# A change to a kernel

A Trainium2 kernel in Tile for eight cores. Each change is traced through the code before it is run; then its result is given, and at the end why.

## The inputs

From the reference program:

~~~python
kernel_name = 'mk_prb_d1_jaxref_r8_7c9216'
~~~

The reference program's inputs, by name, type and shape, before any split over the cores:

~~~text
L0_attn_x: bfloat16 [1, 2048, 256]
L0_attn_Wqkv: bfloat16 [768, 256]
L0_attn_Wout: bfloat16 [256, 256]
L0_ffn_gate_w: bfloat16 [32, 256]
L0_ffn_w11: bfloat16 [32, 128, 256]
L0_ffn_w33: bfloat16 [32, 128, 256]
L0_ffn_w22: bfloat16 [32, 256, 128]
L0_ffn_sw1: bfloat16 [256, 256]
L0_ffn_sw2: bfloat16 [256, 256]
L0_ffn_sw3: bfloat16 [256, 256]
~~~

## The kernel

This version passes the check below. Lines that stand in the diff are not repeated here, as marked.

~~~python
import ml_dtypes
import numpy as np
import concourse.bass as bass
from concourse import mybir
G8 = [list(range(8))]
BF = mybir.dt.bfloat16
F32 = mybir.dt.float32
ALU = mybir.AluOpType
ACTF = mybir.ActivationFunctionType
SH = ("core_a", "core_b", "hbm")
def input_shard_spec():
    return {
        "L0_attn_x": (None, SH, None),
        "L0_attn_Wout": (None, SH),
        "L0_ffn_w11": (SH, None, None),
        "L0_ffn_w33": (SH, None, None),
        "L0_ffn_w22": (SH, None, None),
        "L0_ffn_sw1": (SH, None),
        "L0_ffn_sw3": (SH, None),
        "L0_ffn_sw2": (None, SH),
    }
def _tables():
    inv = 1.0 / 10000.0 ** (np.arange(0, 16, 2, dtype=np.float32) / 16)
    pos = np.arange(2048, dtype=np.float32)
    ang = np.outer(pos, inv)
    ang = np.concatenate([ang, ang], axis=-1)
    cos, sin = np.cos(ang).T, np.sin(ang).T
    sin = sin * np.where(np.arange(16) % 2 == 0, -1.0, 1.0)[:, None]
    rope = np.stack([cos, sin], axis=1).reshape(16, 2, 8, 256).transpose(2, 0, 1, 3)
# ... lines 30 to 35 stand in the diff
    x, out = ins["L0_attn_x"], outs[0]
    small_np, rope_np = _tables()
    small_d = nc.inline_tensor(small_np, name="small_tab")
    rope_d = nc.inline_tensor(rope_np, name="rope_tab")
    cT_all = nc.dram_tensor("cT_all", [4, 2048], BF)
    m_d = nc.dram_tensor("m_d", [2, 16, 128], BF)
    from contextlib import ExitStack
    from itertools import count
    uid = count()
    ET = mybir.EngineType
    with ExitStack() as es:
        sb = es.enter_context(tc.sbuf_pool(name="sb", bufs=1))
        wk = es.enter_context(tc.sbuf_pool(name="wk", bufs=4))
        pp = es.enter_context(tc.sbuf_pool(name="pp", bufs=6))
        psS = es.enter_context(tc.psum_pool(name="psS", bufs=2))
        psA = es.enter_context(tc.psum_pool(name="psA", bufs=1))
        psG = es.enter_context(tc.psum_pool(name="psG", bufs=3))
        es.enter_context(tc.manual_schedule(engines={ET.PE, ET.Activation, ET.DVE, ET.Pool, ET.SP}))
        x_own = sb.tile([128, 2, 256], BF, name="x_own")
        ident_t = sb.tile([128, 128], BF, name="ident")
        ident = ident_t[:]
        wqk = sb.tile([128, 2, 2, 256], BF, name="wqk")
        wa = sb.tile([96, 256], BF, name="wa")
        wv = sb.tile([32, 256], BF, name="wv")
        wc = sb.tile([128, 2, 64], BF, name="wc")
        w11 = sb.tile([128, 4, 256], BF, name="w11")
        w33 = sb.tile([128, 4, 256], BF, name="w33")
        w22 = sb.tile([128, 4, 2, 128], BF, name="w22")
        rope = sb.tile([128, 2, 256], BF, name="rope")
        wqk_d = ins["L0_attn_Wqkv"].rearrange("(a s h d) c -> a s d h c", a=3, h=2, d=16)
        nc.sync.dma_start(out=x_own[:], in_=x[0].rearrange("(n p) d -> p n d", p=128))
        nc.scalar.dma_start(out=ident, in_=small_d[:, :])
        for a in (1, 0):
            for h in range(2):
                nc.sync.dma_start(out=wqk[:, a, h, :], in_=wqk_d[a, :, :, h, :])
        nc.scalar.dma_start(out=wa[64:96], in_=ins["L0_ffn_gate_w"][:, :])
        pid = nc.sync.partition_id()
        nc.sync.dma_start(out=rope[:], in_=rope_d[bass.ds(pid, 1)].rearrange("o p (a f) -> (o p) a f", a=2))
# ... lines 74 to 82 stand in the diff
        Wst = sb.tile([128, 256], BF, name="Wst")
        ones = sb.tile([128, 128], BF, name="ones")
        nc.vector.memset(ones[:], 1.0)
        Vaug = sb.tile([128, 16, 2, 17], BF, name="Vaug")
# ... lines 87 to 95 stand in the diff
            nc.vector.bn_stats(out=st[:, n, :], in_=x_own[:, n, :])
        for n in range(2):
            nc.vector.bn_aggr(out=mv[:, n, :], in_=st[:, n, :])
        veps = sb.tile([128, 2], F32, name="veps")
        nc.vector.tensor_scalar(veps[:], mv[:, :, 1], 1e-5, None, ALU.add)
        negm = sb.tile([128, 2], F32, name="negm")
# ... lines 102 to 110 stand in the diff
                xn[:, n, :], x_own[:, n, :], mv[:, n, 0:1], rstd[:, n : n + 1], ALU.subtract, ALU.mult
            )
        tpr = psA.tile([128, 2, 256], BF, name="tpr", tag="A")
        for k in range(2):
            for n in range(2):
                nc.tensor.transpose(tpr[:, k, n * 128 : n * 128 + 128], x_own[:, n, k * 128 : k * 128 + 128], ident)
        xT_own = sb.tile([128, 2, 256], BF, name="xT_own")
# ... lines 118 to 153 stand in the diff
            cp = wk.tile([128, 2, 256], BF, name="cp", tag="cp", bufs=2)
# ... lines 155 to 172 stand in the diff
        waT = sb.tile([128, 2, 96], BF, name="waT")
        nc.scalar.copy(waT[:], tpa[:])
        lg = psA.tile([128, 3, 32], F32, name="lg", tag="A")
        for n in range(2):
            for k in range(2):
                nc.tensor.matmul(lg[:, n, :], xT_own[:, k, n * 128 : n * 128 + 128], waT[:, k, 64:96], start=k == 0, stop=k == 1)
        for k in range(2):
            nc.tensor.matmul(lg[:, 2, :], ones[:], waT[:, k, 64:96], start=k == 0, stop=k == 1)
        gsum = sb.tile([128, 32], F32, name="gsum")
        nc.vector.tensor_copy(gsum[:], lg[:, 2, :])
        z = sb.tile([128, 2, 32], F32, name="z")
        for n in range(2):
            nc.vector.scalar_tensor_tensor(z[:, n, :], gsum[:], negm[:, n : n + 1], lg[:, n, :], ALU.mult, ALU.add)
        for n in range(2):
            nc.vector.tensor_scalar(z[:, n, :], z[:, n, :], rstd[:, n : n + 1], None, ALU.mult)
        sg = sb.tile([128, 2, 32], F32, name="sg")
        nc.scalar.activation(sg[:], z[:], ACTF.Tanh, scale=0.5)
        gm = sb.tile([128, 2, 8], F32, name="gm")
        nc.vector.tensor_reduce(gm[:], z[:].rearrange("p n (g e) -> p n g e", e=4), mybir.AxisListType.X, ALU.max)
        tpb = psG.tile([128, 2, 32], BF, name="tpb", tag="G")
        for k in range(2):
            nc.tensor.transpose(tpb[:, k, :], wv[:, k * 128 : k * 128 + 128], ident_t[0:32, 0:32])
        WvT = sb.tile([128, 2, 32], BF, name="WvT")
        nc.scalar.copy(WvT[:], tpb[:])
        m8 = sb.tile([128, 2, 8], F32, name="m8")
        pen = sb.tile([128, 2, 8], F32, name="pen")
        zm = sb.tile([128, 2, 32], F32, name="zm")
        m6 = sb.tile([128, 2, 8], F32, name="m6")
        wsel = sb.tile([128, 2, 32], F32, name="wsel")
        wsum = sb.tile([128, 2], F32, name="wsum")
        wrec = sb.tile([128, 2], F32, name="wrec")
        cw = sb.tile([128, 2, 32], BF, name="cw")
        for n in range(2):
            nc.vector.max(out=m8[:, n, :], in_=gm[:, n, :])
        for n in range(2):
            nc.vector.tensor_scalar(pen[:, n, :], gm[:, n, :], m8[:, n, 3:4], -1e30, ALU.is_lt, ALU.mult)
        nc.vector.tensor_tensor(
            zm[:].rearrange("p n (g e) -> p (n g) e", e=4),
            z[:].rearrange("p n (g e) -> p (n g) e", e=4),
            pen[:].rearrange("p n g -> p (n g)").unsqueeze(2).to_broadcast([128, 16, 4]),
            ALU.add,
        )
        for n in range(2):
            nc.vector.max(out=m6[:, n, :], in_=zm[:, n, :])
        nc.vector.tensor_scalar(sg[:], sg[:], 0.5, 0.5, ALU.mult, ALU.add)
        for n in range(2):
            nc.vector.scalar_tensor_tensor(
                wsel[:, n, :], zm[:, n, :], m6[:, n, 5:6], sg[:, n, :], ALU.is_ge, ALU.mult, accum_out=wsum[:, n : n + 1]
            )
        nc.vector.reciprocal(wrec[:], wsum[:])
        for n in range(2):
            nc.vector.tensor_scalar(cw[:, n, :], wsel[:, n, :], wrec[:, n : n + 1], 1.25, ALU.mult, ALU.mult)
        w11T = sb.tile([128, 4, 2, 128], BF, name="w11T")
        w33T = sb.tile([128, 4, 2, 128], BF, name="w33T")
        w22T = sb.tile([128, 4, 256], BF, name="w22T")
        for w, wt, eng in ((w11, w11T, nc.scalar.copy), (w33, w33T, nc.scalar.copy)):
            t8 = psS.tile([128, 4, 2, 128], BF, name="t8", tag="S")
            for e in range(4):
                for k in range(2):
# ... lines 232 to 275 stand in the diff
        nc.vector.tensor_tensor(hs[:], a1s[:], us[:], ALU.mult)
        for j in range(4):
            nc.sync.dma_start(out=stack[32:64, 512 * j : 512 * j + 512], in_=hs[32 * j : 32 * j + 32, :])
        H = sb.tile([128, 4, 2048], BF, name="H")
        def gu(m):
            j, e = m // 4, m % 4
            g = psG.tile([128, 512], F32, name="g", tag="G")
            u = psG.tile([128, 512], F32, name="u", tag="G")
            for k in range(2):
                nc.tensor.matmul(g[:], w11T[:, e, k, :], xch(j, k), start=k == 0, stop=k == 1)
            for k in range(2):
                nc.tensor.matmul(u[:], w33T[:, e, k, :], xch(j, k), start=k == 0, stop=k == 1)
            return m, g, u
        def tanh(un):
            m, g, u = un
            th = wk.tile([128, 512], BF, name="th", tag="th")
            nc.scalar.activation(th[:], g[:], ACTF.Tanh, scale=0.5)
            return m, g, u, th
        def gate(un):
            m, g, u, th = un
            a1 = wk.tile([128, 512], BF, name="a1", tag="a1")
            nc.vector.scalar_tensor_tensor(a1[:], th[:], 1.0, g[:], ALU.add, ALU.mult)
            a2 = wk.tile([128, 512], BF, name="a2", tag="a2")
            nc.vector.tensor_tensor(a2[:], a1[:], u[:], ALU.mult)
            return m, a2
        def hmul(un):
            m, a2 = un
            j, e = m // 4, m % 4
            sl = slice(512 * j, 512 * j + 512)
            nc.gpsimd.tensor_tensor(H[:, e, sl], a2[:], cbc[:, e, sl], ALU.mult)
        def qk(j, kts):
            tiles = []
            for s, kt in enumerate(kts):
                c0 = 128 * max(0, kt - 4 * j)
                S = psS.tile([128, 2, 512], F32, name="S", tag="S")
                tiles.append((kt, c0, S))
            for h in range(2):
                for s, (kt, c0, S) in enumerate(tiles):
                    b = s * 64 + h * 32
                    nc.tensor.matmul(
                        S[:, h, c0:512],
                        KR[b : b + 32, kt * 128 : kt * 128 + 128],
                        QR[b : b + 32, 512 * j + c0 : 512 * j + 512],
                        start=True,
# ... lines 320 to 331 stand in the diff
                        pattern=[[0, 2], [1, 128]],
                        compare_op=ALU.is_ge,
                        fill=0.0,
                        base=0,
                        channel_multiplier=-1,
                    )
                res.append((kt, P))
            return res
        def pv(j, ps, acc):
            for kt, P in ps:
                for qt in range(max(0, kt - 4 * j), 4):
                    for h in range(2):
                        nc.tensor.matmul(
                            acc[:, qt, h, 0:17],
                            P[:, h, qt * 128 : qt * 128 + 128],
                            Vaug[:, kt, h, :],
                            start=kt == 0 and qt == 0 and h == 0,
                            stop=kt == 4 * j + 3 and h == 1,
                            skip_group_check=True,
                        )
        good = sb.tile([128, 4, 4, 2], F32, name="good")
        def norm(j, acc, q0, q1):
            n = q1 - q0
            rec = wk.tile([128, n, 2], F32, name="rec", tag="rec", bufs=2)
            nc.vector.reciprocal(rec[:], acc[:, q0:q1, :, 16])
            on = wk.tile([128, n, 2, 16], BF, name="on", tag="on", bufs=2)
            nc.vector.tensor_tensor(
                on[:].rearrange("p a h d -> p (a h) d"),
                acc[:, q0:q1, :, 0:16].rearrange("p a h d -> p (a h) d"),
                rec[:].rearrange("p a h -> p (a h)").unsqueeze(2).to_broadcast([128, 2 * n, 16]),
                ALU.mult,
            )
            return on
        def check(j, acc, q0, q1):
            ge = wk.tile([128, q1 - q0, 2], F32, name="ge", tag="ge", bufs=2)
            nc.vector.tensor_scalar(ge[:], acc[:, q0:q1, :, 16], SUM_LO, None, ALU.is_ge)
            nc.vector.scalar_tensor_tensor(
                good[:, j, q0:q1], acc[:, q0:q1, :, 16], SUM_HI, ge[:], ALU.is_le, ALU.mult
            )
        def flip(j, on, q0, q1):
            tO = psG.tile([32, 512], BF, name="tO", tag="G")
            n = q1 - q0
            for qt in range(n):
                nc.tensor.transpose(tO[:, qt * 128 : qt * 128 + 128], on[:, qt].rearrange("p h d -> p (h d)"), ident)
            nc.vector.tensor_copy(stack[0:32, 512 * j + 128 * q0 : 512 * j + 128 * q1], tO[:, 0 : 128 * n])
        parts = {}
        def ymoe(t, y, first=True):
            for e in range(4):
                nc.tensor.matmul(
                    y, H[:, e, 128 * t : 128 * t + 128], w22T[:, e, :],
                    start=e == 0 and first, stop=False, skip_group_check=True,
                )
        def part_of(j):
            if j not in parts:
                parts[j] = sb.tile([128, 1024], BF, name=f"part{j}_{next(uid)}")
            return parts[j]
        def yend(t, n, y):
            j = t // 4
            for i in range(n):
                nc.tensor.matmul(
                    y[:, i, :], stack[:, 128 * (t + i) : 128 * (t + i) + 128], Wst[:],
                    start=False, stop=i == n - 1, skip_group_check=True,
                )
            return j, 256 * (t % 4)
        def yout(t, n, y):
            j, c = yend(t, n, y)
            nc.vector.scalar_tensor_tensor(
                part_of(j)[:, c : c + 256 * n],
                x_all[:, t // 2, t % 2 : t % 2 + n].rearrange("p n d -> p (n d)"),
                0.125,
                y[:, 0:n].rearrange("p n d -> p (n d)"),
                ALU.mult,
                ALU.add,
            )
        def ytile(t):
# ... lines 407 to 413 stand in the diff
            red = sb.tile([16, f], BF, name=f"red{j}_{t0}_{next(uid)}")
            fin = sb.tile([128, f], BF, name=f"fin{j}_{t0}_{next(uid)}")
            with tc.collective(replica_groups=G8, shared_outs=[red[:], fin[:]], shared_ins=[pslice], sems=2) as cc:
                inc = cc.remote_dma_broadcast_einops(
                    red[:], pslice, remote_sem=cc.sems[0], reduce="R (S q) f -> S q f", op=ALU.add
                )
                yield
                inc2 = cc.remote_dma_broadcast_einops(fin[:], red[:], remote_sem=cc.sems[1], repeat="R q f -> S (R q) f")
# ... lines 422 to 446 stand in the diff
        flips = []
        exs = []
        ylast = {}
        def ypre(t2):
            ylast[t2] = psG.tile([128, 2, 256], F32, name="yl", tag="G")
            for n in range(2):
                t = 12 + 2 * t2 + n
                nc.tensor.matmul(
                    ylast[t2][:, n, :], ident8[:], x_all[:, t // 2, t % 2, :],
                    start=n == 0, stop=False, skip_group_check=True,
                )
                ymoe(t, ylast[t2][:, n, :], first=False)
        def drain(q):
            while q:
                for _ in q.pop(0):
# ... lines 462 to 467 stand in the diff
            if prev is not None:
                pj, pps, pkt = prev
                if pkt == 1:
                    acc = psA.tile([128, 4, 2, 32], F32, name="acc", tag="A")
                pv(pj, pps, acc)
                if pkt == 4 * pj + 3:
                    done = (pj, 0, 4)
                elif pkt == 13:
                    done = (3, 0, 2)
            ps = expo(j, tiles)
            if un is not None:
                hmul(gate(un))
                un = None
            if done is not None:
                dj, q0, q1 = done
                on = norm(dj, acc, q0, q1)
                check(dj, acc, q0, q1)
                flips.append((gi if dj == 3 else gi + 1, dj, on, q0, q1))
            if flips and flips[0][0] <= gi:
                _, fj, fo, q0, q1 = flips.pop(0)
                flip(fj, fo, q0, q1)
            for t in Y_AT.get(gi, []):
                ytile(t)
                if t % 4 == 3:
                    exs.append(exchange(t // 4))
            if gi == 1:
                with tc.collective(replica_groups=G8, shared_outs=[x_all[:]], sems=1) as cc:
                    inc = cc.remote_dma_broadcast_einops(
                        x_all[:], x_own[:], remote_sem=cc.sems[0], repeat="R p n d -> S p R n d"
                    )
# ... lines 498 to 513 stand in the diff
        nc.vector.tensor_reduce(gmin[:], good[:].rearrange("p a b c -> p (a b c)"), mybir.AxisListType.X, ALU.min)
        flip(3, on, 2, 4)
        gtp = psG.tile([1, 128], BF, name="gtp", tag="G")
        nc.tensor.transpose(gtp[:], gmin[:], ident)
        yend(14, 2, ylast[1])
# ... lines 519 to 552 stand in the diff
        nc.vector.tensor_scalar(flag[:], gm1[:], 0.5, None, ALU.is_lt)
        unsafe = nc.values_load(flag[0:1, 0:1], min_val=0, max_val=1)
        with tc.If(unsafe > 0):
            mneg = sb.tile([128, 128], F32, name="mneg")
            nc.gpsimd.memset(mneg[:], 0.0)
            nc.gpsimd.affine_select(
                mneg[:], mneg[:], pattern=[[-1, 128]], compare_op=ALU.is_ge, fill=-1e30, base=0, channel_multiplier=1
            )
            mall = sb.tile([128, 16, 2, 4], F32, name="mall")
            mrow = sb.tile([128, 2, 16], BF, name="mrow")
            nc.vector.memset(mall[:], -3e38)
            for i in range(16):
                for c in range(i // 4 + 1):
                    w = min(512, 128 * (i + 1) - 512 * c)
                    S = psS.tile([128, 2, 512], F32, name="S", tag="S")
                    for h in range(2):
                        nc.tensor.matmul(
                            S[:, h, 0:w],
                            QR[32 * h : 32 * h + 16, 128 * i : 128 * i + 128],
                            KR[32 * h : 32 * h + 16, 512 * c : 512 * c + w],
                            start=True,
                            stop=True,
                        )
                    if c == i // 4:
                        nc.vector.tensor_tensor(
                            S[:, :, w - 128 : w],
                            S[:, :, w - 128 : w],
                            mneg[:].unsqueeze(1).to_broadcast([128, 2, 128]),
                            ALU.add,
                        )
                    nc.vector.tensor_reduce(mall[:, i, :, c], S[:, :, 0:w], mybir.AxisListType.X, ALU.max)
            nc.vector.tensor_reduce(
                mrow[:].rearrange("p h i -> p i h"), mall[:], mybir.AxisListType.X, ALU.max
            )
            nc.vector.tensor_scalar(mrow[:], mrow[:], -1.0, None, ALU.mult)
            mT = psG.tile([16, 2, 128], BF, name="mT", tag="G")
            for h in range(2):
                nc.tensor.transpose(mT[:, h, :], mrow[:, h, :], ident)
            mTs = sb.tile([16, 2, 128], BF, name="mTs")
            nc.vector.tensor_copy(mTs[:], mT[:])
            nc.sync.dma_start(out=m_d[:, :, :].rearrange("h i q -> i h q"), in_=mTs[:])
            for s in range(2):
                for h in range(2):
                    b = 64 * s + 32 * h + 16
                    nc.sync.dma_start(out=QR[b : b + 1, :], in_=m_d[h : h + 1].rearrange("o i q -> o (i q)"))
            parts.clear()
            for j in range(4):
                acc = psA.tile([128, 4, 2, 32], F32, name="acc", tag="A")
                for i in range(2 * j + 2):
                    kts = [2 * i, 2 * i + 1]
                    pv(j, expo(j, qk(j, kts)), acc)
# ... lines 604 to 608 stand in the diff
~~~

## The check

Each version is built for the chip and then run in the instruction-level simulator with its race detector on. The run must end, and the outputs must be finite and agree with the reference within bounds. A version can fail by a data race, a semaphore race, a deadlock, NaN or inf, wrong values, a read of memory that it has not written, or a refusal by the build. The simulator fills memory that was never written with NaN and refuses most reads of bytes that still belong to an earlier tile. Tile gives a tile its slot at its first write; tiles of one tag take their slots in the order in which the code first writes them, while other ready work may be reordered; a deadlock over slots is found when the kernel is built.

## Change 1, to the kernel above

~~~diff
--- before.py
+++ after.py
@@ -30,6 +30,7 @@
     rope = np.tile(rope.reshape(8, 1, 16, 512), (1, 8, 1, 1)).reshape(8, 128, 512)
     b = ml_dtypes.bfloat16
     return np.eye(128, dtype=np.float32).astype(b), rope.astype(b)
+ONE_PAIR = float(np.frombuffer(b"\x80\x3f\x80\x3f", dtype=np.float32)[0])
 SUM_LO, SUM_HI = 1e-28, 1e30
 def kernel(tc, ins, outs):
     nc = tc.nc
@@ -74,9 +75,6 @@
         nc.sync.dma_start(out=wv[:], in_=ins["L0_attn_Wqkv"][bass.ds(pid * 32 + 512, 32), :])
         nc.sync.dma_start(out=wa[0:32], in_=ins["L0_ffn_sw1"][:, :])
         nc.sync.dma_start(out=wa[32:64], in_=ins["L0_ffn_sw3"][:, :])
-        nc.sync.dma_start(out=w22[:], in_=ins["L0_ffn_w22"].rearrange("e (p two) i -> p e two i", two=2))
-        nc.sync.dma_start(out=wc[:, :, 0:32], in_=ins["L0_attn_Wout"].rearrange("(k p) e -> p k e", p=128))
-        nc.sync.dma_start(out=wc[:, :, 32:64], in_=ins["L0_ffn_sw2"].rearrange("(k p) e -> p k e", p=128))
         mhalf = sb.tile([128, 2], F32, name="mhalf")
         nc.gpsimd.memset(mhalf[:], -0.5)
         stack = sb.tile([128, 2048], BF, name="stack")
@@ -87,9 +85,11 @@
         nc.vector.memset(Vaug[:, :, :, 16:17], 1.0)
         KR = sb.tile([128, 2048], BF, name="KR")
         QR = sb.tile([128, 2048], BF, name="QR")
-        nc.vector.memset(KR[:], 1.0)
+        nc.vector.memset(KR[:].bitcast(F32), ONE_PAIR)
         nc.gpsimd.dma_start(out=w11[:], in_=ins["L0_ffn_w11"].rearrange("e i d -> i e d"))
         nc.gpsimd.dma_start(out=w33[:], in_=ins["L0_ffn_w33"].rearrange("e i d -> i e d"))
+        nc.gpsimd.dma_start(out=w22[:], in_=ins["L0_ffn_w22"].rearrange("e (p two) i -> p e two i", two=2))
+        nc.gpsimd.memset(QR[:].bitcast(F32), 0.0)
         st = sb.tile([128, 2, nc.vector.BN_STATS_DIM], F32, name="st")
         mv = sb.tile([128, 2, 2], F32, name="mv")
         for n in range(2):
@@ -102,9 +102,9 @@
         nc.vector.tensor_scalar(negm[:], mv[:, :, 0], -1.0, None, ALU.mult)
         ident8 = sb.tile([128, 128], BF, name="ident8")
         nc.vector.tensor_scalar(ident8[:], ident, 0.125, None, ALU.mult)
+        sel = sb.tile([128, 16], BF, name="sel")
         rstd = sb.tile([128, 2], F32, name="rstd")
         nc.gpsimd.tensor_tensor(rstd[:], veps[:], mhalf[:], ALU.pow)
-        nc.gpsimd.memset(QR[:], 0.0)
         xn = sb.tile([128, 2, 256], BF, name="xn")
         for n in range(2):
             nc.vector.tensor_scalar(
@@ -118,36 +118,45 @@
         nc.scalar.copy(xT_own[:], tpr[:])
         WT = sb.tile([128, 2, 2, 2, 128], BF, name="WT")
         WS = sb.tile([128, 2, 2, 2, 128], BF, name="WS")
-        for a in (1, 0):
-            tq = psS.tile([128, 2, 2, 128], BF, name="tq", tag="S")
-            for h in range(2):
-                for k in range(2):
-                    nc.tensor.transpose(tq[:, k, h, :], wqk[:, a, h, k * 128 : k * 128 + 128], ident)
-            nc.scalar.copy(WT[:, a], tq[:])
-            sw = WS[:, a].rearrange("p k h (i two) -> p (k h i) two", two=2)
-            sr = tq[:].rearrange("p k h (i two) -> p (k h i) two", two=2)
+        xnT_own = sb.tile([128, 2, 2, 128], BF, name="xnT_own")
+        xnT = sb.tile([128, 2, 8, 2, 128], BF, name="xnT")
+        x_all = sb.tile([128, 8, 2, 256], BF, name="x_all")
+        def wq_half(a, tq, h):
+            for k in range(2):
+                nc.tensor.transpose(tq[:, k, h, :], wqk[:, a, h, k * 128 : k * 128 + 128], ident)
+        def swapped(a, eng):
+            sw, sr = (W[:, a].rearrange("p k h (i two) -> p (k h i) two", two=2) for W in (WS, WT))
             for r in range(2):
-                nc.scalar.copy(sw[:, :, r], sr[:, :, 1 - r])
-        tp = psG.tile([128, 2, 256], BF, name="tpx", tag="G")
-        for k in range(2):
-            for n in range(2):
-                nc.tensor.transpose(tp[:, k, n * 128 : n * 128 + 128], xn[:, n, k * 128 : k * 128 + 128], ident)
-        xnT_own = sb.tile([128, 2, 256], BF, name="xnT_own")
-        nc.vector.tensor_copy(xnT_own[:], tp[:])
-        xnT = sb.tile([128, 8, 2, 256], BF, name="xnT")
-        x_all = sb.tile([128, 8, 2, 256], BF, name="x_all")
-        with tc.collective(replica_groups=G8, shared_outs=[xnT[:]], sems=1) as cc:
-            inc = cc.remote_dma_broadcast_einops(xnT[:], xnT_own[:], remote_sem=cc.sems[0], repeat="R p k t -> S p R k t")
-            cc.wait_inc(cc.sems[0], inc, acquire=[xnT[:]])
+                eng(sw[:, :, r], sr[:, :, 1 - r])
+        def xn_half(n):
+            tp = psG.tile([128, 2, 128], BF, name="tpx", tag="G")
+            for k in range(2):
+                nc.tensor.transpose(tp[:, k, :], xn[:, n, k * 128 : k * 128 + 128], ident)
+            nc.vector.tensor_copy(xnT_own[:, n], tp[:])
+        tq1 = psS.tile([128, 2, 2, 128], BF, name="tq", tag="S")
+        wq_half(1, tq1, 0)
+        xn_half(0)
+        wq_half(1, tq1, 1)
+        xn_half(1)
+        nc.scalar.copy(WT[:, 1], tq1[:])
+        tq0 = psS.tile([128, 2, 2, 128], BF, name="tq", tag="S")
+        wq_half(0, tq0, 0)
+        wq_half(0, tq0, 1)
+        nc.scalar.copy(WT[:, 0], tq0[:])
+        swapped(1, nc.vector.tensor_copy)
+        swapped(0, nc.vector.tensor_copy)
         Kown = sb.tile([128, 2, 256], BF, name="Kown")
         Qown = sb.tile([128, 2, 256], BF, name="Qown")
         for a, dst in ((1, Kown), (0, Qown)):
-            pa = [psS.tile([128, 2, 256], F32, name=f"pa{r}", tag="S") for r in range(2)]
+            if a:
+                pa = [psS.tile([128, 2, 256], F32, name=f"pa{r}", tag="S") for r in range(2)]
+            else:
+                pa = [psG.tile([128, 2, 256], F32, name=f"pb{r}", tag="G") for r in range(2)]
             for r, W in ((0, WT), (1, WS)):
                 for h in range(2):
                     for k in range(2):
                         nc.tensor.matmul(
-                            pa[r][:, h, :], W[:, a, k, h, :], xnT_own[:, k, :], start=k == 0, stop=k == 1
+                            pa[r][:, h, :], W[:, a, k, h, :], xnT_own[:, :, k, :], start=k == 0, stop=k == 1
                         )
             t1 = wk.tile([128, 2, 256], BF, name="t1", tag="rt", bufs=2)
             t2 = wk.tile([128, 2, 256], BF, name="t2", tag="rt2", bufs=2)
@@ -155,18 +164,34 @@
             cb, sb_ = (rope[:, i, :].unsqueeze(1).to_broadcast([128, 2, 256]) for i in range(2))
             nc.scalar.copy(cp[:], pa[0][:])
             nc.vector.tensor_tensor(t1[:], cp[:], cb, ALU.mult)
-            nc.vector.tensor_tensor(t2[:], pa[1][:], sb_, ALU.mult)
+            if a:
+                nc.vector.tensor_tensor(t2[:], pa[1][:], sb_, ALU.mult)
+            else:
+                cp2 = wk.tile([128, 2, 256], BF, name="cp2")
+                nc.scalar.copy(cp2[:], pa[1][:])
+                nc.vector.tensor_tensor(t2[:], cp2[:], sb_, ALU.mult)
             nc.vector.tensor_tensor(dst[:], t1[:], t2[:], ALU.add)
-        with tc.collective(replica_groups=G8, shared_outs=[KR[:], QR[:]], sems=1) as cc:
-            inc = 0
-            for own, dst in ((Kown, KR), (Qown, QR)):
+        with tc.collective(replica_groups=G8, shared_outs=[xnT[:], KR[:], QR[:]], sems=4) as cc:
+            incs = [
+                cc.remote_dma_broadcast_einops(
+                    xnT[:, n], xnT_own[:, n], remote_sem=cc.sems[n], repeat="R p k t -> S p R k t"
+                )
+                for n in range(2)
+            ]
+            for n in range(2):
+                cc.wait_inc(cc.sems[n], incs[n], acquire=[xnT[:, n]])
+            incs = []
+            for i, (own, dst) in enumerate(((Kown, KR), (Qown, QR))):
+                inc = 0
                 for h in range(2):
                     for s in range(2):
                         b = 64 * s + 32 * h
                         inc += cc.remote_dma_broadcast_einops(
-                            dst[b : b + 16, :], own[:, h, :], remote_sem=cc.sems[0], rearrange="R (S d) t -> S d (R t)"
+                            dst[b : b + 16, :], own[:, h, :], remote_sem=cc.sems[2 + i], rearrange="R (S d) t -> S d (R t)"
                         )
-            cc.wait_inc(cc.sems[0], inc, acquire=[KR[:], QR[:]])
+                incs.append(inc)
+            cc.wait_inc(cc.sems[2], incs[0], acquire=[KR[:]])
+            cc.wait_inc(cc.sems[3], incs[1], acquire=[QR[:]])
         tpa = psG.tile([128, 2, 96], BF, name="tpa", tag="G")
         for k in range(2):
             nc.tensor.transpose(tpa[:, k, :], wa[:, k * 128 : k * 128 + 128], ident_t[0:96, 0:96])
@@ -232,44 +257,53 @@
                     nc.tensor.transpose(t8[:, e, k, :], w[:, e, k * 128 : k * 128 + 128], ident)
             eng(wt[:], t8[:])
         def xch(j, k):
-            return xnT[:, 2 * j : 2 * j + 2, k, :]
+            return xnT[:, :, 2 * j : 2 * j + 2, k, :].rearrange("p n r t -> p r n t")
         cbc = sb.tile([128, 4, 2048], BF, name="cbc")
         def load_cbc(j):
             nc.sync.dma_start(
                 out=cbc[:, :, 512 * j : 512 * j + 512],
                 in_=cT_all[:, 512 * j : 512 * j + 512].unsqueeze(0).to_broadcast([128, 4, 512]),
             )
-        vps = psA.tile([128, 16, 32], F32, name="vps", tag="A")
-        for kt in range(16):
-            for k in range(2):
-                nc.tensor.matmul(
-                    vps[:, kt, :],
-                    xnT[:, kt // 2, k, (kt % 2) * 128 : (kt % 2) * 128 + 128],
-                    WvT[:, k, :],
-                    start=k == 0,
-                    stop=k == 1,
-                )
+        t8 = psS.tile([128, 4, 2, 128], BF, name="t8", tag="S")
+        for e in range(4):
+            for k in range(2):
+                nc.tensor.transpose(t8[:, e, k, :], w22[:, e, k, :], ident)
+        nc.scalar.copy(w22T[:].rearrange("p e (d k) -> p e k d", k=2), t8[:])
+        vps = psG.tile([128, 16, 32], F32, name="vps", tag="G")
+        for n in range(2):
+            for r in range(8):
+                for k in range(2):
+                    nc.tensor.matmul(
+                        vps[:, 2 * r + n, :], xnT[:, n, r, k, :], WvT[:, k, :], start=k == 0, stop=k == 1
+                    )
         gs = psG.tile([128, 512], F32, name="gs", tag="G")
         us = psG.tile([128, 512], F32, name="us", tag="G")
         for ps, c0 in ((gs, 0), (us, 32)):
             for k in range(2):
                 for j in range(4):
                     nc.tensor.matmul(ps[32 * j : 32 * j + 32, :], waT[:, k, c0 : c0 + 32], xch(j, k), start=k == 0, stop=k == 1)
-        tpw = psG.tile([32, 256], BF, name="tpw", tag="G")
+        tpw = psS.tile([32, 256], BF, name="tpw", tag="S")
         for n in range(2):
             nc.tensor.transpose(tpw[:, n * 128 : n * 128 + 128], cw[:, n, :], ident)
         cT_own = sb.tile([32, 256], BF, name="cT_own")
         nc.vector.tensor_copy(cT_own[:], tpw[:])
+        nc.vector.tensor_copy(Vaug[:, :, :, 0:16], vps[:].rearrange("p t (h d) -> p t h d", h=2))
         with tc.collective(replica_groups=G8, shared_outs=[cT_all[:, :]], sems=1) as cc:
             inc = cc.remote_dma_broadcast_einops(cT_all[:, :], cT_own[:], remote_sem=cc.sems[0], rearrange="R (S e) t -> S e (R t)")
             cc.wait_inc(cc.sems[0], inc, acquire=[cT_all[:, :]])
-        for j in range(4):
+        load_cbc(0)
+        nc.sync.dma_start(out=wc[:, :, 0:32], in_=ins["L0_attn_Wout"].rearrange("(k p) e -> p k e", p=128))
+        nc.sync.dma_start(out=wc[:, :, 32:64], in_=ins["L0_ffn_sw2"].rearrange("(k p) e -> p k e", p=128))
+        for j in range(1, 4):
             load_cbc(j)
         nc.gpsimd.memset(stack[64:128], 0.0)
         nc.gpsimd.memset(Wst[64:128], 0.0)
+        with nc.allow_low_precision("ones and zeros"):
+            nc.vector.tensor_reduce(
+                sel[:], ident.rearrange("p (r q) -> p q r", r=8), mybir.AxisListType.X, ALU.add
+            )
         ths = wk.tile([128, 512], BF, name="ths", tag="th")
         nc.scalar.activation(ths[:], gs[:], ACTF.Tanh, scale=0.5)
-        nc.vector.tensor_copy(Vaug[:, :, :, 0:16], vps[:].rearrange("p t (h d) -> p t h d", h=2))
         a1s = wk.tile([128, 512], BF, name="a1s", tag="a1")
         nc.vector.scalar_tensor_tensor(a1s[:], ths[:], 1.0, gs[:], ALU.add, ALU.mult)
         hs = sb.tile([128, 512], BF, name="hs")
@@ -320,12 +354,23 @@
                         stop=True,
                     )
             return tiles
+        tri = sb.tile([128, 128], BF, name="tri")
+        nc.gpsimd.affine_select(
+            tri[:], ones[:], pattern=[[1, 128]], compare_op=ALU.is_ge, fill=0.0, base=0, channel_multiplier=-1
+        )
         def expo(j, tiles):
             res = []
             for kt, c0, S in tiles:
                 P = pp.tile([128, 2, 512], BF, name="P", tag="P")
                 nc.scalar.activation(P[:, :, c0:512], S[:, :, c0:512], ACTF.Exp, scale=0.25)
-                if kt >= 4 * j:
+                if kt == 15:
+                    nc.vector.tensor_tensor(
+                        P[:, :, c0 : c0 + 128],
+                        P[:, :, c0 : c0 + 128],
+                        tri[:].unsqueeze(1).to_broadcast([128, 2, 128]),
+                        ALU.mult,
+                    )
+                elif kt >= 4 * j:
                     nc.gpsimd.affine_select(
                         P[:, :, c0 : c0 + 128],
                         P[:, :, c0 : c0 + 128],
@@ -407,7 +452,7 @@
             y = psG.tile([128, 1, 256], F32, name="y", tag="G")
             ymoe(t, y[:, 0, :])
             yout(t, 1, y)
-        def exchange(j, t0=0, n=4):
+        def exchange(j, t0=0, n=4, last=None):
             part = parts[j]
             f = 256 * n
             pslice = part[:, 256 * t0 : 256 * t0 + f]
@@ -422,25 +467,26 @@
                 yield
                 cc.wait_inc(cc.sems[0], inc, acquire_for_writing=[pslice])
                 cc.wait_inc(cc.sems[1], inc2, acquire=[fin[:]])
+            if last is not None:
+                for i in range(2):
+                    nc.vector.tensor_copy(last[i][:], fin[:, 512 * i : 512 * i + 512])
+                return
             r0 = 512 * j + 128 * t0
             nc.sync.dma_start(
                 out=out[0, r0 : r0 + 128 * n, :].rearrange("(t p) d -> p t d", p=128),
                 in_=fin[:].rearrange("p (t d) -> p t d", t=n),
             )
         un = None
-        t8 = psG.tile([128, 4, 2, 128], BF, name="t8", tag="G")
-        for e in range(4):
-            for k in range(2):
-                nc.tensor.transpose(t8[:, e, k, :], w22[:, e, k, :], ident)
-        nc.scalar.copy(w22T[:].rearrange("p e (d k) -> p e k d", k=2), t8[:])
-        tpc = psG.tile([64, 256], BF, name="tpc", tag="G")
-        for k in range(2):
-            nc.tensor.transpose(tpc[:, k * 128 : k * 128 + 128], wc[:, k, :], ident)
-        nc.scalar.copy(Wst[0:32], tpc[0:32])
-        nc.scalar.mul(Wst[32:64], tpc[32:64], 0.5)
+        def wout():
+            tpc = psG.tile([64, 256], BF, name="tpc", tag="G")
+            for k in range(2):
+                nc.tensor.transpose(tpc[:, k * 128 : k * 128 + 128], wc[:, k, :], ident)
+            nc.scalar.copy(Wst[0:32], tpc[0:32])
+            nc.scalar.mul(Wst[32:64], tpc[32:64], 0.5)
         groups = [(j, [2 * i, 2 * i + 1]) for j in range(4) for i in range(2 * j + 2)]
         Y_AT = {gi: [gi - 6] for gi in range(6, 18)}
         PRE_AT = {17: 0, 18: 1}
+        GU_AT = {gi: gi + 1 for gi in range(8)} | {gi: gi for gi in range(9, 16)}
         hm = None
         prev = None
         acc = None
@@ -462,6 +508,7 @@
                     pass
         def flat(ap):
             return ap.rearrange("p n d -> p (n d)")
+        un = tanh(gu(0))
         for gi, (j, kts) in enumerate(groups):
             tiles = qk(j, kts)
             done = None
@@ -498,16 +545,29 @@
                     cc.wait_inc(cc.sems[0], inc, acquire=[x_all[:]])
             if gi in PRE_AT:
                 ypre(PRE_AT[gi])
-            if gi < 16:
-                un = tanh(gu(gi))
+            if gi == 4:
+                wout()
+            if gi in GU_AT:
+                un = tanh(gu(GU_AT[gi]))
             while exs and next(exs[0], 0) == 0:
                 exs.pop(0)
             prev = (j, ps, kts[-1])
         drain(exs)
         part3 = part_of(3)
+        gall = sb.tile([1, 8, 16], BF, name="gall")
+        a2a = [sb.tile([128, 512], BF, name=f"a2a{i}") for i in range(2)]
+        red = [sb.tile([16, 512], BF, name=f"red3{i}") for i in range(2)]
+        fin = [sb.tile([128, 512], BF, name=f"fin3{i}") for i in range(2)]
+        half = [part3[:, 512 * i : 512 * i + 512] for i in range(2)]
+        A2A, GATH = "R (S q) f -> S (R q) f", "R q f -> S (R q) f"
+        def fold(i):
+            for c, eng in ((0, nc.scalar.copy), (1, nc.vector.tensor_copy)):
+                ps = psG.tile([16, 256], F32, name="fold", tag="G")
+                nc.tensor.matmul(ps[:], sel[:], a2a[i][:, 256 * c : 256 * c + 256], start=True, stop=True)
+                eng(red[i][:, 256 * c : 256 * c + 256], ps[:])
         pv(3, prev[1], acc)
         yend(12, 2, ylast[0])
-        nc.scalar.copy(part3[:, 0:512], flat(ylast[0]))
+        nc.scalar.copy(half[0], flat(ylast[0]))
         on = norm(3, acc, 2, 4)
         check(3, acc, 2, 4)
         gmin = sb.tile([128, 1], BF, name="gmin")
@@ -519,34 +579,22 @@
         gl = sb.tile([1, 16], BF, name="gl")
         nc.vector.tensor_reduce(gl[:, 0:1], gtp[:], mybir.AxisListType.X, ALU.min)
         nc.vector.tensor_copy(gl[:, 1:16], gl[:, 0:1].to_broadcast([1, 15]))
-        nc.scalar.copy(part3[:, 512:768], ylast[1][:, 0, :])
-        nc.vector.tensor_copy(part3[:, 768:1024], ylast[1][:, 1, :])
-        gall = sb.tile([1, 8, 16], BF, name="gall")
-        red = [sb.tile([16, 512], BF, name=f"red3{i}") for i in range(2)]
-        fin = [sb.tile([128, 512], BF, name=f"fin3{i}") for i in range(2)]
-        half = [part3[:, 512 * i : 512 * i + 512] for i in range(2)]
-        SCAT, GATH = "R (S q) f -> S q f", "R q f -> S (R q) f"
-        with tc.collective(replica_groups=G8, shared_outs=[gall[:]], sems=1) as cc:
-            inc = cc.remote_dma_broadcast_einops(gall[:], gl[:], remote_sem=cc.sems[0], repeat="R p f -> S p R f")
-            cc.wait_inc(cc.sems[0], inc, acquire=[gall[:]])
-        with tc.collective(replica_groups=G8, shared_outs=[red[0][:]], shared_ins=[half[0]], sems=1) as cc:
-            inc = cc.remote_dma_broadcast_einops(red[0][:], half[0], remote_sem=cc.sems[0], reduce=SCAT, op=ALU.add)
-            cc.wait_inc(cc.sems[0], inc, acquire=[red[0][:]], acquire_for_writing=[half[0]])
+        nc.scalar.copy(half[1], flat(ylast[1]))
         with tc.collective(
-            replica_groups=G8, shared_outs=[red[1][:], fin[0][:], fin[1][:]], shared_ins=[half[1]], sems=3
+            replica_groups=G8, shared_outs=[a2a[0][:], a2a[1][:], fin[0][:], fin[1][:], gall[:]], sems=5
         ) as cc:
-            i0 = cc.remote_dma_broadcast_einops(red[1][:], half[1], remote_sem=cc.sems[0], reduce=SCAT, op=ALU.add)
-            i1 = cc.remote_dma_broadcast_einops(fin[0][:], red[0][:], remote_sem=cc.sems[1], repeat=GATH)
-            cc.wait_inc(cc.sems[0], i0, acquire=[red[1][:]], acquire_for_writing=[half[1]])
-            i2 = cc.remote_dma_broadcast_einops(fin[1][:], red[1][:], remote_sem=cc.sems[2], repeat=GATH)
-            cc.wait_inc(cc.sems[1], i1, acquire=[fin[0][:]])
-            cc.wait_inc(cc.sems[2], i2, acquire=[fin[1][:]])
-        for i in range(2):
-            r0 = 1536 + 256 * i
-            nc.sync.dma_start(
-                out=out[0, r0 : r0 + 256, :].rearrange("(t p) d -> p t d", p=128),
-                in_=fin[i][:].rearrange("p (t d) -> p t d", t=2),
-            )
+            ia = cc.remote_dma_broadcast_einops(a2a[0][:], half[0], remote_sem=cc.sems[0], rearrange=A2A)
+            ig = cc.remote_dma_broadcast_einops(gall[:], gl[:], remote_sem=cc.sems[4], repeat="R p f -> S p R f")
+            cc.wait_inc(cc.sems[0], ia, acquire=[a2a[0][:]])
+            fold(0)
+            ib = cc.remote_dma_broadcast_einops(a2a[1][:], half[1], remote_sem=cc.sems[1], rearrange=A2A)
+            i0 = cc.remote_dma_broadcast_einops(fin[0][:], red[0][:], remote_sem=cc.sems[2], repeat=GATH)
+            cc.wait_inc(cc.sems[4], ig, acquire=[gall[:]])
+            cc.wait_inc(cc.sems[1], ib, acquire=[a2a[1][:]])
+            fold(1)
+            i1 = cc.remote_dma_broadcast_einops(fin[1][:], red[1][:], remote_sem=cc.sems[3], repeat=GATH)
+            cc.wait_inc(cc.sems[2], i0, acquire=[fin[0][:]])
+            cc.wait_inc(cc.sems[3], i1, acquire=[fin[1][:]])
         gm1 = sb.tile([1, 1], F32, name="gm1")
         nc.vector.tensor_reduce(gm1[:], gall[:].rearrange("p r f -> p (r f)"), mybir.AxisListType.X, ALU.min)
         flag = sb.tile([1, 1], mybir.dt.int32, name="flag")
@@ -604,5 +652,11 @@
                 flip(j, norm(j, acc, 0, 4), 0, 4)
                 for t in range(4):
                     ytile(4 * j + t)
-                for _ in exchange(j):
+                for _ in exchange(j, last=fin if j == 3 else None):
                     pass
+        for i in range(2):
+            r0 = 1536 + 256 * i
+            nc.sync.dma_start(
+                out=out[0, r0 : r0 + 256, :].rearrange("(t p) d -> p t d", p=128),
+                in_=fin[i][:].rearrange("p (t d) -> p t d", t=2),
+            )
~~~

### Trace

1. Hunks in order.
 - `ONE_PAIR` is added.
 - The w22 load moves from SP to the Pool queue, and the wc loads move to after `load_cbc(0)`.
 - The KR and QR memsets become F32 views, with QR's earlier.
 - `sel` [128,16] is new.
 - WT/WS are built from tq1/tq0 (tag S), `swapped` runs on DVE, and `tpx` (tag G) is split in halves.
 - xnT becomes [128,2,8,2,128] and xnT_own [128,2,2,128].
 - Q's projections use pb0/pb1 (tag G), and `cp2` is new.
 - The xnT, KR and QR broadcasts join one collective with 4 semaphores.
 - `xch` and `vps` get new indices; vps moves to G, w22's t8 and tpw to S.
 - `tri` is new, for kt 15.
 - `exchange(last=)`, `wout` and `GU_AT` are new.
 - The tail becomes all-to-all plus `fold`, and the last output DMA moves after the `If`.

2. Memset values. Bytes `80 3f 80 3f` are two little-endian bf16 0x3f80, each 1.0. As fp32 this is 0x3f803f80, finite and near 1.002, so the Python float holds it exactly. KR has 2048 bf16, or 1024 fp32, per partition: a whole number. QR gets zeros. Both memsets stand before the collective that lists KR and QR in `shared_outs`, so a remote write cannot be overwritten by a later memset.

3. Tag S (2 slots, 4 KiB each) in first-write order: tq1, tq0, pa0, pa1, t8(w11), t8(w33), t8(w22), tpw, then S. pa0 needs `nc.scalar.copy(WT[:, 1], tq1[:])`; pa1 needs the WT[:,0] copy. Both ACT copies precede `cp`, and `swapped` now reads WT rather than PSUM, so it holds no slot. tpw needs cw, whose DVE chain is ahead of `cT_own` and depends on lg, already issued on PE. No cycle.

4. Tag G (3 slots): tpx, tpx, pb0, pb1, tpa, tpb, vps, gs, us, then g and u of `gu(0)`. pb1 takes the first tpx slot, freed by the DVE copy into xnT_own. tpa takes the second tpx slot. tpb takes pb0's, freed by ACT `cp`; vps takes pb1's, freed by the `cp2` copy. g then needs vps free: the Vaug copy was moved ahead of it on DVE. u needs gs free: ths and a1s stand before. Would Vaug's old place after ths have mattered? It no longer arises. Banks: S 4 + A 1 + G 3 = 8.

5. Layout of xnT. `xn_half(n)` stores [k, t] under n. Projection operand `xnT_own[:, :, k, :]` is (n,t) = 256 tokens in order. `xch(j,k)` gives p, r, n, t with r of 2, n of 2, t of 128: 512 tokens in rank, half, token order, matching columns 512j onward. It has three free dims, and partitions come from dim 0. `vps[:, 2r+n]` uses `xnT[:, n, r, k, :]`: r=0,n=0 is tile 0; r=3,n=1 is tile 7; r=7,n=1 is tile 15. The halves run n outermost, but each start/stop pair closes before the next `start`, so the bank-wide bit clear that the Trainium skill's PSUM page describes destroys no open sum.

6. First collective. Semaphores 0 and 1 count one half of xnT each, 2 counts KR's four broadcasts, 3 QR's four. `inc` is reset to 0 per tensor, and each wait uses its own total. Nothing shares a semaphore. Can the xnT waits block KR's issue for ever? Every core issues both halves before waiting, and Kown/Qown are computed from xnT_own only, so the waits are met.

7. Weight loads. w22 is filled by the Pool DMA before its transposes. wc[0:32] and wc[32:64] columns are both written before `wout` at gi 4, which writes Wst[0:64]; Wst[64:128] is memset. The first reader is `ytile(0)` at gi 6.

8. `GU_AT`. Before the loop m=0; gi 0..7 issue m 1..8; gi 8 none; gi 9..15 issue m 9..15. All 16 units occur once. Each is consumed by `hmul(gate(un))` one group later, and `un = None` stops a repeat. H readers: t=0 at gi 6 needs m≤3, done by gi 3. t=4 at gi 10 needs m≤7, done at gi 7. t=8 at gi 14 needs m≤11, done at gi 12. ypre(0) at gi 17 needs m≤15, done at gi 16. At gi 4, `gate` has already released m=4's tiles, so tpc, g and u fit three slots.

9. `tri` keeps i − p ≥ 0, the same rule as the old select. For kt=15, c0=384, so [384:512] is masked; shapes are [128,2,128] in bf16 in SBUF. One difference: an infinite exp times 0 gives NaN where the select gave 0. That needs 0.25·S above about 88; no printed line shows inputs of that size.

10. `sel[p,q]` sums ident[p,16r+q] over r: 1 where p mod 16 = q. It is a sum of ones and zeros in bf16, inside `allow_low_precision`. A2A sends rows 16S..16S+15 of each core R to partitions 16R.. of core S. `fold` is sel.T @ a2a: [16,128]×[128,256] into [16,256] fp32, 1 KiB, with start and stop both set. Columns 256c for c=0,1 cover red's 512. GATH puts red at partition 16R+q of every core. The sum agrees with the old reduce.

11. Tail semaphores: 0 and 1 for the two A2A, 2 and 3 for the gathers, 4 for gall; each incremented by one call and waited once. `shared_ins` is gone with the reduce; the source is now pushed, as Kown's is. Is half rewritten while being sent? `parts.clear()` makes the fallback allocate a new part, and no later line writes half. a2a is read by `fold(i)` only after its `acquire`. red[i] is written by both engines before its gather and not again.

12. Tail PSUM. At gi 18 both ylast tiles are live and tO uses the third slot. After the loop the half[0] copy frees ylast[0]; tO and gtp then use the free slots. half[1]'s copy is issued before `fold(0)`, so the fold tiles find slots. Within one `fold` call ACT and DVE read different fold tiles that are live together, hence different banks.

13. Output. In the fallback, `last[i]` receives columns 512i..512i+511 of the local [128,1024] fin: two token tiles each. The outer fin was acquired on semaphores 2 and 3 before the `If`, and the DMA after it reads whichever was written last. The name `fin` inside `exchange` is local and does not hide the argument.

14. Space: a2a adds 2 KiB per partition, cp2 at most 4 KiB, tri 256 bytes, sel 32. The growth is small.

15. Nothing found fails. The riskiest access is `fold` reading a2a from remote writes, closed by `cc.wait_inc(cc.sems[0], ia, acquire=[a2a[0][:]])` and its twin. Remaining doubt lies in how the builder treats the merged collectives. The forecast is a pass.

Verdict before the run: it passes the check (chance of passing: 79 in 100).

### Result

The version passed the check.

## Why change 1 passed

A near version deadlocked:

~~~text
concourse.bass_interp.DeadlockException: Deadlock detected!
Tile tpw_395 (needed by I-396, InstMatmult from kernel.py::287) is waiting for a slot of tag 'G' of pool 'psG' (bufs=3); all of that tag's slots are held by gs_377, us_378, vps_344.
If the tiles on a line above must be live at the same time, raise bufs= for their tag or give some of them another tag.
Core 0, ins I-397, InstMatmult from kernel.py::287 deadlocked waiting for instruction I-396, InstMatmult from kernel.py::287 to start in instruction I-397
Core 0, ins I-399, InstTensorCopy from kernel.py::289 deadlocked waiting for instruction I-396, InstMatmult from kernel.py::287 to complete in instruction I-399
[cut]
~~~

From that version to this one:

~~~diff
--- before.py
+++ after.py
@@ -283,5 +283,5 @@
                 for j in range(4):
                     nc.tensor.matmul(ps[32 * j : 32 * j + 32, :], waT[:, k, c0 : c0 + 32], xch(j, k), start=k == 0, stop=k == 1)
-        tpw = psG.tile([32, 256], BF, name="tpw", tag="G")
+        tpw = psS.tile([32, 256], BF, name="tpw", tag="S")
         for n in range(2):
             nc.tensor.transpose(tpw[:, n * 128 : n * 128 + 128], cw[:, n, :], ident)
~~~

The easiest place to break is `tpw`. When it is first written, `vps`, `gs` and `us` hold the three slots of tag `G`. `vps` is released by the `Vaug[:, :, :, 0:16]` copy, which on DVE stands after `nc.vector.tensor_copy(cT_own[:], tpw[:])`; `gs` and `us` are released by `a1s` and `hs`, later still.

The near version took `tpw` from `psG`. Its message names `tpw_395` waiting while `gs_377, us_378, vps_344` hold the tag, and I-399, the copy out of `tpw`, waiting for I-396. The closing link is likely the DVE order: the `Vaug` copy, which would free `vps`, is queued behind I-399, and `tc.manual_schedule` lists DVE. That copy waits for `tpw`, so the cycle closes. The build found it, so nothing reached a chip.

Here `tpw = psS.tile([32, 256], BF, name="tpw", tag="S")` is the eighth tile of tag `S`, after the `t8` tiles of `w33` and `w22`. Those are freed by ACT copies into `w33T` and `w22T`, which read PE transposes and stand behind no ACT instruction that needs the `Vaug` copy, so `tpw` never waits for the DVE copy behind it. The rule, that a tile waits for a slot at its first write, is in the stated check and the message.

The trace in hindsight. The forecast was right. Step 3 decides it: it puts `tpw` in tag `S` and finds the DVE chain of `cw` ahead of `cT_own`, though it names neither ACT copy that frees the slot nor the cycle that tag `G` would give. Step 12 is false in "At gi 18 both ylast tiles are live and tO uses the third slot": kts 12 and 13 are group 18, processed as `prev` at gi 19, so that `tO` is written at gi 19. Step 6 treats a wait as able to block issue; `cc.wait_inc` by default only declares a count, so the question is moot. Step 2 takes local program order to protect KR and QR from peers' writes; that rests on the collective's ready signals, not printed. The pass settles step 15's builder doubt.

To carry over. When a PSUM tile changes tag, list what holds that tag's slots at its first write and which instruction frees each; on a manually ordered engine, none of the needed frees may stand behind an instruction that reads the new tile.
